# Moving the position/bias table split (PT) out of the prologue onto the token buffers xb[2], xb[3] and dmb

A Trainium2 kernel in raw Bass, reviewed for correctness before it was run.

## The reference

~~~python
import numpy as np
import jax
import jax.numpy as jnp
def _softmax(x, axis=-1):
    return jax.nn.softmax(x, axis=axis)
def _gelu(x):
    return jax.nn.gelu(x, approximate=True)
def _silu(x):
    return jax.nn.silu(x)
def _sigmoid(x):
    return jax.nn.sigmoid(x)
def _layernorm(x, axis=-1, eps=1e-05):
    m = jnp.mean(x, axis=axis, keepdims=True)
    v = jnp.var(x, axis=axis, keepdims=True)
    return (x - m) / jnp.sqrt(v + eps)
def _scatter_add(tgt, idx, src, axis=0):
    return tgt.at[idx].add(src)
def _segment_sum(src, seg, n):
    return jax.ops.segment_sum(src, seg, n)
kernel_name = 'mk_cond_resid_d2_seqx_r2_440241'
def setup_inputs(seed: int=0):
    np.random.seed(seed)
    _w = jnp.asarray
    def _rec_inputs():
        import jax
        import jax.numpy as jnp
        _rk = jax.random.key(seed)
        x = 7.22e-05 + 1 * jax.random.normal(jax.random.fold_in(_rk, 1), (4, 1024, 512), jnp.float32)
        _lenS = 1024 - jax.random.randint(jax.random.fold_in(_rk, 7), (4,), 0, max(1, 1024 // 4) + 1, jnp.int32)
        _lenS2 = 1024 - jax.random.randint(jax.random.fold_in(_rk, 8), (4,), 0, max(1, 1024 // 4) + 1, jnp.int32)
        cond_512 = 0.0061147 + 1.02565 * jax.random.normal(jax.random.fold_in(_rk, 11), (4, 256), jnp.float32)
        itok_BxS_0_999 = jax.random.randint(jax.random.fold_in(_rk, 12), (4, 1024), 0, 500, jnp.int32)
        itok_BxS_0_4 = jax.random.randint(jax.random.fold_in(_rk, 13), (4, 1024), 0, 5, jnp.int32)
        cond_64 = 0.0990542 + 1.04422 * jax.random.normal(jax.random.fold_in(_rk, 15), (4, 64), jnp.float32)
        fside_Bx32_0 = -0.136436 + 0.990155 * jax.random.normal(jax.random.fold_in(_rk, 16), (4, 32), jnp.float32)
        _validS = jnp.arange(1024)[None, :] < _lenS[:, None]
        _validS2 = jnp.arange(1024)[None, :] < _lenS2[:, None]
        _causal = jnp.tril(jnp.ones((1024, 1024), dtype=bool))
        mask_BxS_ik0 = jnp.where(jnp.broadcast_to(_validS[:, :], (4, 1024)), 0, 1).astype(jnp.int32)
        return (x, cond_512, itok_BxS_0_999, itok_BxS_0_4, cond_64, fside_Bx32_0, mask_BxS_ik0)
    x, cond_512, itok_BxS_0_999, itok_BxS_0_4, cond_64, fside_Bx32_0, mask_BxS_ik0 = _rec_inputs()
    def _L0_cond_setup():
        import jax, jax.numpy as jnp
        import numpy as np
        import math
        HEAD_NUM = 16
        EPS = 1e-08
        def modulated_linear(x, s, aff_w, aff_b, w, b):
            style = s @ aff_w.T + aff_b
            w_mod = w[None, :, :] * style[:, None, :]
            demod = jax.lax.rsqrt(jnp.sum(w_mod * w_mod, axis=2) + EPS)
            w_mod = w_mod * demod[:, :, None]
            return jnp.einsum('bni,boi->bno', x, w_mod) + b
        key = jax.random.key(seed)
        ks = jax.random.split(key, 6)
        B, N, F, S = (8, 512, 512, 256)
        return {'x': jax.random.normal(ks[0], (B, N, F), dtype=jnp.float32), 's': jax.random.normal(ks[1], (B, S), dtype=jnp.float32), 'k_aff_w': jax.random.normal(ks[2], (F, S), dtype=jnp.float32) * 0.02, 'k_aff_b': jnp.ones((F,), dtype=jnp.float32), 'k_w': jax.random.normal(ks[3], (F, F), dtype=jnp.float32) * 0.02, 'k_b': jnp.zeros((F,), dtype=jnp.float32), 'o_aff_w': jax.random.normal(ks[4], (F, S), dtype=jnp.float32) * 0.02, 'o_aff_b': jnp.ones((F,), dtype=jnp.float32), 'o_w': jax.random.normal(ks[5], (F, F), dtype=jnp.float32) * 0.02, 'o_b': jnp.zeros((F,), dtype=jnp.float32)}
    _L0_cond_all = _L0_cond_setup()
    _L0_cond_in = {k: v for k, v in _L0_cond_all.items() if k in ('k_aff_w', 'k_aff_b', 'k_w', 'k_b', 'o_aff_w', 'o_aff_b', 'o_w', 'o_b')}
    del _L0_cond_all
    def _L1_cond_setup():
        import jax, jax.numpy as jnp
        import numpy as np
        EPS = 1e-05
        def _ln(x, g, b):
            m = jnp.mean(x, axis=-1, keepdims=True)
            v = jnp.mean((x - m) ** 2, axis=-1, keepdims=True)
            return (x - m) * jax.lax.rsqrt(v + EPS) * g + b
        def _mlp_ln(s, W1, b1, W2, b2, g, b):
            h = jax.nn.silu(s @ W1 + b1) @ W2 + b2
            return _ln(h, g, b)
        key = jax.random.key(seed)
        B, S, D = (4, 1024, 512)
        MEM, NOI, RES = (256, 64, 32)
        ks = jax.random.split(key, 40)
        ki = iter(range(40))
        def nrm(shape, scale=0.02):
            return jax.random.normal(ks[next(ki)], shape, jnp.float32) * scale
        def gamma(shape):
            return jnp.ones(shape, jnp.float32) + nrm(shape)
        inp = {'x': jax.random.normal(ks[next(ki)], (B, S, D), jnp.float32), 'pathway_ids': jax.random.randint(ks[next(ki)], (B, S), 0, 500), 'compartment_ids': jax.random.randint(ks[next(ki)], (B, S), 0, 5), 'time_steps': jax.random.randint(ks[next(ki)], (B, S), 0, 5), 'scale_type': jax.random.randint(ks[next(ki)], (B, S), 0, 3), 'memory_state': jax.random.normal(ks[next(ki)], (B, MEM), jnp.float32), 'noise_state': jax.random.normal(ks[next(ki)], (B, NOI), jnp.float32), 'resource_state': jax.random.normal(ks[next(ki)], (B, RES), jnp.float32), 'pw_g': gamma((500, D)), 'pw_b': nrm((500, D)), 'cp_g': gamma((5, D)), 'cp_b': nrm((5, D)), 'tm_g': gamma((5, D)), 'tm_b': nrm((5, D)), 'ms_g': gamma((3, D)), 'ms_b': nrm((3, D)), 'mem_W1': nrm((MEM, D)), 'mem_b1': jnp.zeros((D,)), 'mem_W2': nrm((D, D)), 'mem_b2': jnp.zeros((D,)), 'mem_g': gamma((D,)), 'mem_be': jnp.zeros((D,)), 'noi_W1': nrm((NOI, D)), 'noi_b1': jnp.zeros((D,)), 'noi_W2': nrm((D, D)), 'noi_b2': jnp.zeros((D,)), 'noi_g': gamma((D,)), 'noi_be': jnp.zeros((D,)), 'res_W1': nrm((RES, D)), 'res_b1': jnp.zeros((D,)), 'res_W2': nrm((D, D)), 'res_b2': jnp.zeros((D,)), 'res_g': gamma((D,)), 'res_be': jnp.zeros((D,)), 'int_W1': nrm((6 * D, D)), 'int_b1': jnp.zeros((D,)), 'int_W2': nrm((D, D)), 'int_b2': jnp.zeros((D,)), 'int_g': gamma((D,)), 'int_be': jnp.zeros((D,)), 'aw': jnp.ones((6,), jnp.float32) / 6.0}
        return inp
    _L1_cond_all = _L1_cond_setup()
    _L1_cond_in = {k: v for k, v in _L1_cond_all.items() if k in ('pw_g', 'pw_b', 'cp_g', 'cp_b', 'tm_g', 'tm_b', 'ms_g', 'ms_b', 'mem_W1', 'mem_b1', 'mem_W2', 'mem_b2', 'mem_g', 'mem_be', 'noi_W1', 'noi_b1', 'noi_W2', 'noi_b2', 'noi_g', 'noi_be', 'res_W1', 'res_b1', 'res_W2', 'res_b2', 'res_g', 'res_be', 'int_W1', 'int_b1', 'int_W2', 'int_b2', 'int_g', 'int_be', 'aw')}
    del _L1_cond_all
    return {'x': x, 'cond_512': cond_512, 'itok_BxS_0_999': itok_BxS_0_999, 'itok_BxS_0_4': itok_BxS_0_4, 'cond_64': cond_64, 'fside_Bx32_0': fside_Bx32_0, 'mask_BxS_ik0': mask_BxS_ik0, 'L0_cond_k_aff_w': _L0_cond_in['k_aff_w'], 'L0_cond_k_aff_b': _L0_cond_in['k_aff_b'], 'L0_cond_k_w': _L0_cond_in['k_w'], 'L0_cond_k_b': _L0_cond_in['k_b'], 'L0_cond_o_aff_w': _L0_cond_in['o_aff_w'], 'L0_cond_o_aff_b': _L0_cond_in['o_aff_b'], 'L0_cond_o_w': _L0_cond_in['o_w'], 'L0_cond_o_b': _L0_cond_in['o_b'], 'L1_cond_pw_g': _L1_cond_in['pw_g'], 'L1_cond_pw_b': _L1_cond_in['pw_b'], 'L1_cond_cp_g': _L1_cond_in['cp_g'], 'L1_cond_cp_b': _L1_cond_in['cp_b'], 'L1_cond_tm_g': _L1_cond_in['tm_g'], 'L1_cond_tm_b': _L1_cond_in['tm_b'], 'L1_cond_ms_g': _L1_cond_in['ms_g'], 'L1_cond_ms_b': _L1_cond_in['ms_b'], 'L1_cond_mem_W1': _L1_cond_in['mem_W1'], 'L1_cond_mem_b1': _L1_cond_in['mem_b1'], 'L1_cond_mem_W2': _L1_cond_in['mem_W2'], 'L1_cond_mem_b2': _L1_cond_in['mem_b2'], 'L1_cond_mem_g': _L1_cond_in['mem_g'], 'L1_cond_mem_be': _L1_cond_in['mem_be'], 'L1_cond_noi_W1': _L1_cond_in['noi_W1'], 'L1_cond_noi_b1': _L1_cond_in['noi_b1'], 'L1_cond_noi_W2': _L1_cond_in['noi_W2'], 'L1_cond_noi_b2': _L1_cond_in['noi_b2'], 'L1_cond_noi_g': _L1_cond_in['noi_g'], 'L1_cond_noi_be': _L1_cond_in['noi_be'], 'L1_cond_res_W1': _L1_cond_in['res_W1'], 'L1_cond_res_b1': _L1_cond_in['res_b1'], 'L1_cond_res_W2': _L1_cond_in['res_W2'], 'L1_cond_res_b2': _L1_cond_in['res_b2'], 'L1_cond_res_g': _L1_cond_in['res_g'], 'L1_cond_res_be': _L1_cond_in['res_be'], 'L1_cond_int_W1': _L1_cond_in['int_W1'], 'L1_cond_int_b1': _L1_cond_in['int_b1'], 'L1_cond_int_W2': _L1_cond_in['int_W2'], 'L1_cond_int_b2': _L1_cond_in['int_b2'], 'L1_cond_int_g': _L1_cond_in['int_g'], 'L1_cond_int_be': _L1_cond_in['int_be'], 'L1_cond_aw': _L1_cond_in['aw']}
def reference(x, cond_512, itok_BxS_0_999, itok_BxS_0_4, cond_64, fside_Bx32_0, mask_BxS_ik0, L0_cond_k_aff_w, L0_cond_k_aff_b, L0_cond_k_w, L0_cond_k_b, L0_cond_o_aff_w, L0_cond_o_aff_b, L0_cond_o_w, L0_cond_o_b, L1_cond_pw_g, L1_cond_pw_b, L1_cond_cp_g, L1_cond_cp_b, L1_cond_tm_g, L1_cond_tm_b, L1_cond_ms_g, L1_cond_ms_b, L1_cond_mem_W1, L1_cond_mem_b1, L1_cond_mem_W2, L1_cond_mem_b2, L1_cond_mem_g, L1_cond_mem_be, L1_cond_noi_W1, L1_cond_noi_b1, L1_cond_noi_W2, L1_cond_noi_b2, L1_cond_noi_g, L1_cond_noi_be, L1_cond_res_W1, L1_cond_res_b1, L1_cond_res_W2, L1_cond_res_b2, L1_cond_res_g, L1_cond_res_be, L1_cond_int_W1, L1_cond_int_b1, L1_cond_int_W2, L1_cond_int_b2, L1_cond_int_g, L1_cond_int_be, L1_cond_aw):
    import jax
    import jax.numpy as jnp
    def _L0_cond_ref(x, s, k_aff_w, k_aff_b, k_w, k_b, o_aff_w, o_aff_b, o_w, o_b):
        import jax, jax.numpy as jnp
        import numpy as np
        import math
        HEAD_NUM = 16
        EPS = 1e-08
        def modulated_linear(x, s, aff_w, aff_b, w, b):
            style = s @ aff_w.T + aff_b
            w_mod = w[None, :, :] * style[:, None, :]
            demod = jax.lax.rsqrt(jnp.sum(w_mod * w_mod, axis=2) + EPS)
            w_mod = w_mod * demod[:, :, None]
            return jnp.einsum('bni,boi->bno', x, w_mod) + b
        B, N, F = x.shape
        H = HEAD_NUM
        D = F // H
        kx = modulated_linear(x, s, k_aff_w, k_aff_b, k_w, k_b)
        kx = kx.reshape(B, N, H, D)
        q = k = v = kx
        scores = jnp.einsum('bnhd,bnjd->bnhj', q, k) / math.sqrt(D)
        A = jax.nn.softmax(scores, axis=-1)
        out = jnp.einsum('bnhj,bnjd->bnhd', A, v).reshape(B, N, F)
        out = modulated_linear(out, s, o_aff_w, o_aff_b, o_w, o_b)
        return out
    def _L1_cond_ref(x, pathway_ids, compartment_ids, time_steps, scale_type, memory_state, noise_state, resource_state, pw_g, pw_b, cp_g, cp_b, tm_g, tm_b, ms_g, ms_b, mem_W1, mem_b1, mem_W2, mem_b2, mem_g, mem_be, noi_W1, noi_b1, noi_W2, noi_b2, noi_g, noi_be, res_W1, res_b1, res_W2, res_b2, res_g, res_be, int_W1, int_b1, int_W2, int_b2, int_g, int_be, aw):
        import jax, jax.numpy as jnp
        import numpy as np
        EPS = 1e-05
        def _ln(x, g, b):
            m = jnp.mean(x, axis=-1, keepdims=True)
            v = jnp.mean((x - m) ** 2, axis=-1, keepdims=True)
            return (x - m) * jax.lax.rsqrt(v + EPS) * g + b
        def _mlp_ln(s, W1, b1, W2, b2, g, b):
            h = jax.nn.silu(s @ W1 + b1) @ W2 + b2
            return _ln(h, g, b)
        h = _ln(x, pw_g[pathway_ids], pw_b[pathway_ids])
        h = _ln(h, cp_g[compartment_ids], cp_b[compartment_ids])
        t = _ln(x, tm_g[time_steps], tm_b[time_steps])
        m = x + _mlp_ln(memory_state, mem_W1, mem_b1, mem_W2, mem_b2, mem_g, mem_be)[:, None, :]
        n = x + _mlp_ln(noise_state, noi_W1, noi_b1, noi_W2, noi_b2, noi_g, noi_be)[:, None, :]
        r = x + _mlp_ln(resource_state, res_W1, res_b1, res_W2, res_b2, res_g, res_be)[:, None, :]
        s = _ln(x, ms_g[scale_type], ms_b[scale_type])
        w = jax.nn.softmax(aw)
        cat = jnp.concatenate([w[0] * h, w[1] * t, w[2] * m, w[3] * n, w[4] * r, w[5] * s], axis=-1)
        return _mlp_ln(cat, int_W1, int_b1, int_W2, int_b2, int_g, int_be)
    x = x + _L0_cond_ref(x, cond_512, L0_cond_k_aff_w, L0_cond_k_aff_b, L0_cond_k_w, L0_cond_k_b, L0_cond_o_aff_w, L0_cond_o_aff_b, L0_cond_o_w, L0_cond_o_b)
    x = x + _L1_cond_ref(x, itok_BxS_0_999, itok_BxS_0_4, itok_BxS_0_4, mask_BxS_ik0, cond_512, cond_64, fside_Bx32_0, L1_cond_pw_g, L1_cond_pw_b, L1_cond_cp_g, L1_cond_cp_b, L1_cond_tm_g, L1_cond_tm_b, L1_cond_ms_g, L1_cond_ms_b, L1_cond_mem_W1, L1_cond_mem_b1, L1_cond_mem_W2, L1_cond_mem_b2, L1_cond_mem_g, L1_cond_mem_be, L1_cond_noi_W1, L1_cond_noi_b1, L1_cond_noi_W2, L1_cond_noi_b2, L1_cond_noi_g, L1_cond_noi_be, L1_cond_res_W1, L1_cond_res_b1, L1_cond_res_W2, L1_cond_res_b2, L1_cond_res_g, L1_cond_res_be, L1_cond_int_W1, L1_cond_int_b1, L1_cond_int_W2, L1_cond_int_b2, L1_cond_int_g, L1_cond_int_be, L1_cond_aw)
    return x
_drawn_inputs = setup_inputs
def setup_inputs(seed=0):
    import zlib
    import numpy as np
    out = dict(_drawn_inputs(seed))
    spreads = {'L0_cond_k_aff_b': (1.0, 0.2),
     'L0_cond_k_b': (0.0, 0.1),
     'L0_cond_o_aff_b': (1.0, 0.2),
     'L0_cond_o_b': (0.0, 0.1),
     'L1_cond_mem_b1': (0.0, 0.533),
     'L1_cond_mem_b2': (0.0, 0.1),
     'L1_cond_mem_be': (0.0, 0.8),
     'L1_cond_noi_b1': (0.0, 0.414),
     'L1_cond_noi_b2': (0.0, 0.1),
     'L1_cond_noi_be': (0.0, 0.8),
     'L1_cond_res_b1': (0.0, 0.445),
     'L1_cond_res_b2': (0.0, 0.1),
     'L1_cond_res_be': (0.0, 0.8),
     'L1_cond_int_b1': (0.0, 0.1),
     'L1_cond_int_b2': (0.0, 0.1),
     'L1_cond_int_be': (0.0, 0.1),
     'L1_cond_aw': (0.1666666716337204, 0.6)}
    factors = {'fside_Bx32_0': 2.703,
     'L1_cond_pw_g': 8.0,
     'L1_cond_pw_b': 8.0,
     'L1_cond_cp_g': 8.0,
     'L1_cond_cp_b': 8.0,
     'L1_cond_tm_g': 8.0,
     'L1_cond_tm_b': 8.0,
     'L1_cond_ms_g': 8.0,
     'L1_cond_ms_b': 8.0,
     'L1_cond_mem_g': 8.0,
     'L1_cond_noi_g': 8.0,
     'L1_cond_res_W1': 2.761,
     'L1_cond_res_g': 8.0,
     'L1_cond_int_g': 5.163}
    for name, (base, spread) in spreads.items():
        noise = np.random.default_rng([zlib.crc32(name.encode()), seed]).standard_normal(out[name].shape)
        drawn = base * np.exp(spread * noise) if base else spread * noise
        out[name] = jnp.asarray(drawn.astype(out[name].dtype))
    for name, factor in factors.items():
        out[name] = (out[name] * factor).astype(out[name].dtype)
    return out
~~~

## The kernel before

This version passed the check below.

Parts that the change does not touch are left out, as marked.

~~~python
import numpy as np
import concourse.bass as bass
from concourse import mybir
from contextlib import ExitStack
F32 = mybir.dt.float32
F32R = mybir.dt.float32r
BF16 = mybir.dt.bfloat16
F16 = mybir.dt.float16
I32 = mybir.dt.int32
U32 = mybir.dt.uint32
ALU = mybir.AluOpType
ACT = mybir.ActivationFunctionType
AX = mybir.AxisListType
NG = 32
NT = 16
SCALE = 32.0 ** -0.5
NEG = -1.0e30
PROLOGUE = set("""c_eps c_z c_bd12 c_bd3 c_ids sty styl stsq wsq dmm dme dmp s3_0 s3_1 s3_2 s3_3 s3_4 s3_5
s3_6 wm ws we wd wr w6 gw mz m1 mh mh2 mt mhT m2 mv0 mv1 mv2 mv3 mv4 mv5 mv6 mv7 mu vT lz lb Pm xa wh wl
pbs""".split())
class Queues:
    def __init__(self):
# ... lines 23 to 25 left out
        self.owner = {}
    def put(self, eng, fn, key=None, needs=(), dma=False):
        waits = []
        for n in needs:
# ... lines 30 to 52 left out
def build(nc, A, out):
    Q = Queues()
    put = Q.put
    ctx = ExitStack()
    with ctx:
        def sb(name, shape, dt=F32, c=ctx):
            return c.enter_context(nc.sbuf_tensor(name, shape, dt))
# ... lines 60 to 67 left out
        GT = {n: sb("G" + n, [128, 512], BF16) for n in "ths"}
        PT = sb("PT", [128, 512], BF16)
# ... lines 70 to 74 left out
        WL = {(n, p): sb(f"W{n}{p}", [128, 4, 512], F32R) for n in ("k", "o", "2") for p in "hl"}
        NRING = 2
# ... lines 77 to 82 left out
        OH = [sb(f"OH{i}", [128, 256], BF16) for i in range(2)]
# ... lines 84 to 93 left out
        SE = sb("SE", [128, 512])
        ET = sb("ET", [128, 512])
        e12 = sb("e12", [128, 512, 2], F16)
        ahi = sb("ahi", [128, 4, 128], F32R)
        alo = sb("alo", [128, 4, 128], F32R)
        xb = [sb(f"xb{i}", [128, 512]) for i in range(4)]
        ps = {n: ctx.enter_context(nc.psum_tensor(n, [128, 512], F32))
              for n in ("acc0", "acc1", "tok0", "tok1", "xp0", "xp1")}
        att = ctx.enter_context(nc.psum_tensor("att", [128, 1024], F32))
        main = ExitStack()
        pro = ExitStack()
        with pro:
            psb = lambda n, s, d=F32: sb(n, s, d, pro)
            P = dict(
                h=psb("p_h", [128, 512]), hT=psb("p_hT", [128, 4, 128]),
                L0=psb("p_L0", [128, 4, 96]), L1=psb("p_L1", [128, 4, 96]), L2=psb("p_L2", [128, 4, 96]),
                t0=psb("p_t0", [128, 512]), t1=psb("p_t1", [128, 512]), t2=psb("p_t2", [128, 512]),
                tabT=psb("p_tabT", [128, 4, 128]),
                condT=psb("p_condT", [128, 4, 4]), abc=psb("p_abc", [128, 2, 4]),
# ... lines 113 to 121 left out
        pgb = sb("pgb", [128, 1024])
        dmb = sb("dmb", [128, 512])
        tok_n = [0]
        tok_free = [(), ()]
# ... lines 126 to 145 left out
        r_n = [0]
        r_free = {}
        r_use = {}
        def load_chunk(src, slot=None):
            if slot is None:
                slot = slots[r_n[0] % len(slots)]
                r_n[0] += 1
            name, t = slot
            n = r_use[name] = r_use.get(name, -1) + 1
            free, r_free[name] = r_free.get(name, ()), None
            put("sp", lambda e: e.dma_start(t, src), (name, n), free, dma=True)
            return name, t, (name, n)
        def mm(e, o, a, b, start=False):
            return e.matmul(o, a, b, start=start, stop=True, skip_group_check=True)
        def three(e, o, ah, al, bh, bl, start):
            mm(e, o, ah, bh, start)
            mm(e, o, ah, bl)
            return mm(e, o, al, bh)
        def consts():
            put("sp", lambda e: e.dma_start(P["condT"][:, :, :], A["condT"]), ("c_cond", 0), dma=True)
            put("act", lambda e: e.dma_start(P["abc"][:, :, :], A["affb"]), ("c_abc", 0), dma=True)
            put("act", lambda e: e.dma_start(cst[:, :], A["cst"]), ("c_cst", 0), dma=True)
            put("act", lambda e: e.dma_start(ident[:, :], A["ident"]), ("c_id", 0), dma=True)
            put("act", lambda e: e.dma_start(P["t0"][:, :], A["rows_b"]), ("c_rb", 0), dma=True)
            put("act", lambda e: e.dma_start(selT[:, :, :], A["selT"]), ("c_sel", 0), dma=True)
            put("dve", lambda e: e.memset(eps5, 1e-5), ("c_eps", 0))
            put("dve", lambda e: e.memset(P["L2"][:, :, :], 0.0), ("c_z", 0))
            put("pool", lambda e: e.memset(BD12[:, :, :, :, :].bitcast(U32), 0), ("c_bd12", 0))
            put("pool", lambda e: e.memset(BD3[:, :, :, :].bitcast(U32), 0), ("c_bd3", 0))
            put("pool", lambda e: e.memset(ids[:, :], 0), ("c_ids", 0))
        def consts2():
            put("act", lambda e: e.dma_start(maskL[:, :], A["maskL"]), ("c_mL", 0), dma=True)
            put("act", lambda e: e.dma_start(maskR[:, :], A["maskR"]), ("c_mR", 0), dma=True)
            put("act", lambda e: e.dma_start(P["aw"][:, :], A["aw"].partition_broadcast(128)), ("c_aw", 0), dma=True)
            put("act", lambda e: e.dma_start(pidx[:, :], A["pidx"]), ("c_pidx", 0), dma=True)
            put("act", lambda e: e.dma_start(P["tabT"][:, :, :], A["tabT"]), ("c_tabT", 0), dma=True)
        def consts3():
            put("sp", lambda e: e.dma_start(gint[:, :], A["int_g"].partition_broadcast(128)), ("c_gi", 0), r_free["cgi"], dma=True)
            put("sp", lambda e: e.dma_start(beint[:, :], A["int_be"].partition_broadcast(128)), ("c_be", 0), r_free["cbe"], dma=True)
        def split3(src, dst, tag, needs):
            a, b = P["t1"], P["t2"]
            p1, p2 = b[:, 0:256].bitcast(BF16), b[:, 256:512].bitcast(BF16)
            k = lambda i: (f"s3_{i}", tag)
            put("act", lambda e: e.copy(p1, src), k(0), list(needs) + [("s3_5", tag - 1)])
            put("dve", lambda e: e.tensor_tensor(src, src, p1, ALU.subtract), k(1), [k(0), *needs])
            put("dve", lambda e: e.tensor_scalar(a[:, :], p1, cst[:, 1:2], None, ALU.mult), k(2), [k(0), ("c_cst", 0), ("s3_6", tag - 1)])
            put("act", lambda e: e.copy(p2, src), k(3), [k(1)])
            put("dve", lambda e: e.tensor_tensor(src, src, p2, ALU.subtract), k(4), [k(3)])
            put("dve", lambda e: e.scalar_tensor_tensor(out=a[:, :], in0=p2, scalar=cst[:, 2:3], in1=a[:, :], op0=ALU.mult, op1=ALU.add), k(5), [k(2), k(3)])
            put("dve", lambda e: e.scalar_tensor_tensor(out=dst, in0=src, scalar=cst[:, 3:4], in1=a[:, :], op0=ALU.mult, op1=ALU.add), k(6), [k(4), k(5)])
        def bias_table():
            split3(P["t0"][:, :], biasT[:, :], 0, [("c_rb", 0)])
            r_free["ct0"] = (("s3_6", 0),)
        def g_table(n):
            name, w = (("t", 1), ("s", 5), ("h", 0))[n]
            sl, c, key = load_chunk(A["rows_" + name], w_slots[0][2 + n % 2])
            put("dve", lambda e: e.tensor_scalar(c, c, w6[:, w:w + 1], None, ALU.mult), ("gw", n), [key, ("w6", 0)])
            split3(c, GT[name][:, :], 1 + n, [("gw", n)])
            r_free[sl] = (("s3_6", 1 + n),)
        def weights_softmax():
            aw = P["aw"]
            put("dve", lambda e: e.tensor_reduce(small[:, 1:2], aw[:, :], axis=AX.X, op=ALU.max), ("wm", 0), [("c_aw", 0)])
            put("dve", lambda e: e.tensor_scalar(aw[:, :], aw[:, :], small[:, 1:2], None, ALU.subtract), ("ws", 0), [("wm", 0)])
            put("act", lambda e: e.activation(aw[:, :], aw[:, :], ACT.Exp), ("we", 0), [("ws", 0)])
            put("dve", lambda e: e.tensor_reduce(small[:, 2:3], aw[:, :], axis=AX.X, op=ALU.add), ("wd", 0), [("we", 0)])
            put("dve", lambda e: e.reciprocal(small[:, 3:4], small[:, 2:3]), ("wr", 0), [("wd", 0)])
            put("dve", lambda e: e.tensor_scalar(w6[:, :], aw[:, :], small[:, 3:4], None, ALU.mult), ("w6", 0), [("wr", 0)])
        aff_slots = ((None, None), (("cSE", SE[:, :]), ("cET", ET[:, :])))
        more_slots = [("cgi", gint[:, :]), ("cbe", beint[:, :])]
        w_slots = ((("cr0", P["r0"][:, :]), ("cr1", P["r1"][:, :]), ("cxb2", xb[2][:, :]), ("cxb3", xb[3][:, :])),
                   (("pgb0", pgb[:, 0:512]), ("pgb1", pgb[:, 512:1024]), ("cz", z[:, :]), ("ct0", P["t0"][:, :])))
        def style(L):
            nm = "ko"[L]
            s, bank, free = xp_bank()
            cs = [load_chunk(A[nm + "_affT"][st], aff_slots[L][st]) for st in range(2)]
            for kt in range(4):
                for st in range(2):
                    put("pe", lambda e, kt=kt, st=st: mm(
                        e, bank[:, kt * 4:kt * 4 + 4], cs[st][1][:, kt * 128:kt * 128 + 128], P["condT"][:, st, :], start=(kt == 0 and st == 0)),
                        ("sty", L) if (kt == 3 and st == 1) else None, [cs[st][2], ("c_cond", 0), *free])
            for c in cs:
                r_free[c[0]] = (("sty", L),)
            put("dve", lambda e: e.tensor_tensor(
                styl[:, L, :, :], bank[:, 0:16].rearrange("p (k b) -> p k b", b=4),
                P["abc"][:, L, :].unsqueeze(2).to_broadcast([128, 4, 4]), ALU.add), ("styl", L), [("sty", L), ("c_abc", 0)])
            xp_free[s] = (("styl", L),)
            put("dve", lambda e: e.tensor_tensor(P["st2"][:, L, :, :], styl[:, L, :, :], styl[:, L, :, :], ALU.mult), ("stsq", L), [("styl", L)])
        def demodulation(L):
# ... lines 234 to 236 left out
            for kt in range(4):
# ... lines 238 to 240 left out
                for ob in range(4):
                    put("pe", lambda e, y=y, kt=kt, ob=ob: mm(e, bank[:, ob * 4:ob * 4 + 4], y[:, ob * 128:ob * 128 + 128], P["st2"][:, L, kt, :], start=(kt == 0 and ob == 0)),
                        ("dmm", L * 4 + kt) if ob == 3 else None, [("wsq", L * 4 + kt), ("stsq", L), *free])
                y_free[ys] = (("dmm", L * 4 + kt),)
            dm_bank[L] = s, bank
        dm_bank = {}
        def demodulation2(L):
            s, bank = dm_bank[L]
            v = P["v"][:, L, :]
            put("dve", lambda e: e.tensor_scalar(v, bank[:, 0:16], 1e-8, None, ALU.add), ("dme", L), [("dmm", L * 4 + 3)])
            xp_free[s] = (("dme", L),)
            put("pool", lambda e: e.tensor_tensor(dmT[:, L, :], v, mh.to_broadcast([128, 16]), ALU.pow), ("dmp", L), [("dme", L), ("c_cst", 0)])
        kept = {}
        def mod_rows(b, L):
            n = b * 2 + L
            s, bank, free = xp_bank()
            for ob in range(4):
                put("pe", lambda e, ob=ob: mm(e, bank[:, ob * 128:ob * 128 + 128], dmT[:, L, ob * 4 + b:ob * 4 + b + 1].to_broadcast([128, 128]), ident[:, :], start=(ob == 0)),
                    ("dbc", n) if ob == 3 else None, [("dmp", L), ("c_id", 0), *free])
            put("act", lambda e: e.copy(dmb[:, :], bank[:, :]), ("dmb", n), [("dbc", n), ("stt", 4 * n - 1)])
            xp_free[s] = (("dmb", n),)
        def mod_load(b, L, kts):
            for kt in kts:
                mod_chunk[b, L, kt] = kept[L][kt] if b == 0 else load_chunk(A["ko"[L] + "_wT"][kt])
        mod_chunk = {}
        def mod_weights(b, L, kts):
            nm = "ko"[L]
            n = b * 2 + L
            last_use = ("A", 8 * b - 1) if L == 0 else ("O", 8 * b - 1)
            ys_ = {}
            for kt in [*kts, None]:
                if kt is not None:
# ... lines 273 to 275 left out
                    put("dve", lambda e, c=c, y=y, kt=kt: e.scalar_tensor_tensor(
                        out=y[:, :], in0=c[1], scalar=styl[:, L, kt, b:b + 1], in1=dmb[:, :], op0=ALU.mult, op1=ALU.mult),
                        ("stt", 4 * n + kt), [c[2], ("dmb", n), ("styl", L), *yf])
                    r_free[c[0]] = (("stt", 4 * n + kt),)
                    put("act", lambda e, y=y, kt=kt: e.copy(WL[nm, "h"][:, kt, :], y[:, :]), ("mwh", 4 * n + kt), [("stt", 4 * n + kt), last_use])
                kp = kts[-1] if kt is None else kt - 1
                if kp >= kts[0]:
                    ys, y = ys_[kp]
# ... lines 284 to 303 left out
        nets = [("mem", 0, (0, 1)), ("noi", 32, (2,)), ("res", 64, (3,))]
        def zeros(bank, i, needs):
            z0 = P["L2"][:, :, :].rearrange("p a b -> p (a b)")
            put("pe", lambda e: mm(e, bank[:, 0:384], z0[:, 0:128], z0, start=True), None, needs)
            put("pe", lambda e: mm(e, bank[:, 384:512], z0[:, 0:128], z0[:, 0:128]), ("mz", i))
        def mlp1():
# ... lines 310 to 318 left out
            cv = load_chunk(A["rows_v"][0])
            put("dve", lambda e: e.tensor_tensor(h[:, :], bank[:, :], cv[1], ALU.add), ("mh", 0), [("m1", 4), cv[2]])
            r_free[cv[0]] = (("mh", 0),)
            put("act", lambda e: e.activation(h[:, :], h[:, :], ACT.Silu), ("mh2", 0), [("mh", 0)])
            yield
            s, bank2, free = xp_bank()
            for kt in range(4):
# ... lines 326 to 328 left out
            xp_free[s] = (("mhT", 0),)
            yield
        def mlp2():
            h, hT = P["h"], P["hT"]
            bank = ps["acc1"]
            zeros(bank, 1, [("mh", 0)])
            for i, (n, r, _) in enumerate(nets):
                for kt in range(4):
                    sl, c, key = load_chunk(A[n + "_w2"][kt])
                    put("pe", lambda e, r=r, kt=kt, c=c: mm(e, bank[r:r + 4, :], hT[:, kt, r:r + 4], c),
                        ("m2", i * 4 + kt), [key, ("mhT", 0)])
                    r_free[sl] = (("m2", i * 4 + kt),)
                    yield
            cv = [load_chunk(A["rows_v"][j]) for j in (1, 2, 3)]
            put("dve", lambda e: e.tensor_tensor(h[:, :], bank[:, :], cv[0][1], ALU.add), ("mv0", 0), [("m2", 11), cv[0][2], ("mt", 3)])
            r_free[cv[0][0]] = (("mv0", 0),)
            table_rows(5, 2, [("mz", 1)])
            bs = small[:, 8:14]
            mv = small[:, 14:16]
            put("dve", lambda e: e.bn_stats(bs, h[:, :]), ("mv1", 0), [("mv0", 0)])
            put("dve", lambda e: e.bn_aggr(mv, bs), ("mv2", 0), [("mv1", 0)])
            put("pool", lambda e: e.tensor_tensor(small[:, 16:17], mv[:, 1:2], eps5, ALU.add), ("mv3", 0), [("mv2", 0), ("c_eps", 0)])
            put("pool", lambda e: e.tensor_tensor(small[:, 17:18], small[:, 16:17], mh, ALU.pow), ("mv4", 0), [("mv3", 0), ("c_cst", 0)])
            put("dve", lambda e: e.tensor_scalar(h[:, :], h[:, :], mv[:, 0:1], small[:, 17:18], ALU.subtract, ALU.mult), ("mv5", 0), [("mv4", 0)])
            put("dve", lambda e: e.tensor_tensor(h[:, :], h[:, :], cv[1][1], ALU.mult), ("mv6", 0), [("mv5", 0), cv[1][2]])
            r_free[cv[1][0]] = (("mv6", 0),)
            put("dve", lambda e: e.tensor_tensor(h[:, :], h[:, :], cv[2][1], ALU.add), ("mv7", 0), [("mv6", 0), cv[2][2]])
            r_free[cv[2][0]] = (("mv7", 0),)
            yield
        def mlp3():
            h, hT = P["h"], P["hT"]
# ... lines 360 to 364 left out
            xp_free[s] = (("vT", 0),)
            yield
        spec = [("m", 2, "hT", 0, 4, 64), ("n", 3, "hT", 32, 4, 64), ("r", 4, "hT", 64, 4, 64),
                ("t", 1, "tabT", 32, 5, 0), ("s", 5, "tabT", 64, 3, 32), ("h", 0, "tabT", 0, 5, 0)]
        block_of = {"h": 0, "t": 1, "m": 2, "n": 3, "r": 4, "s": 5}
        Pp = ps["acc0"]
        def LB(slot):
            if slot < 3:
                return P[f"L{slot}"][:, :, :]
            return (xb[2], xb[3], dmb)[slot - 3][:, 0:384].rearrange("p (a b) -> p a b", b=96)
        def table_rows(j, slot, free):
            name, w, src, c0, n, base = spec[j]
            t = LB(slot)
            put("pool", lambda e: e.memset(t, 0.0), ("lz", j), free)
            for rep in range(3):
                put("dve", lambda e, rep=rep: e.tensor_scalar(t[:, :, base + 8 * rep:base + n + 8 * rep], P[src][:, :, c0:c0 + n], w6[:, w:w + 1], None, ALU.mult),
                    ("lb", 3 * j + rep), [("lz", j), ("w6", 0), ("vT", 0) if src == "hT" else ("c_tabT", 0)])
        def w1_ths(j, start=False):
            name = spec[j][0]
            t = LB(j - 3)
            for kt in range(4):
                sl, c, key = load_chunk(A["int_w1"][block_of[name] * 4 + kt])
                put("pe", lambda e, kt=kt, c=c: mm(e, Pp[0:96, :], t[:, kt, :], c, start=(start and kt == 0)), ("Pm", (j - 3) * 4 + kt), [key, ("lb", 3 * j + 2)])
                rd = split_weight(c, [key], W1[name, "h"], W1[name, "l"], kt, ("pool", "dve")[kt % 2])
                r_free[sl] = (("Pm", (j - 3) * 4 + kt), *rd)
                w1_done[name] = [*w1_done.get(name, ()), *rd]
                yield
        def w1_x():
            Ls = [LB(j + 3) for j in range(3)]
            for kt in range(4):
                xacc = (P["h"], P["t1"])[kt % 2]
                for j in range(3):
                    name, w = spec[j][:2]
                    sl, c, key = load_chunk(A["int_w1"][block_of[name] * 4 + kt])
                    i = 12 + kt * 3 + j
                    put("pe", lambda e, j=j, kt=kt, c=c: mm(e, Pp[0:96, :], Ls[j][:, kt, :], c), ("Pm", i), [key, ("lb", 3 * j + 2)])
                    if j == 0:
                        put("dve", lambda e, c=c, w=w, xacc=xacc: e.tensor_scalar(xacc[:, :], c, w6[:, w:w + 1], None, ALU.mult), ("xa", 3 * kt), [key, ("mu", 3), ("s3_6", 3), *xfree[kt % 2]])
                    else:
                        put("dve", lambda e, c=c, w=w, xacc=xacc: e.scalar_tensor_tensor(out=xacc[:, :], in0=c, scalar=w6[:, w:w + 1], in1=xacc[:, :], op0=ALU.mult, op1=ALU.add),
                            ("xa", 3 * kt + j), [key, ("xa", 3 * kt + j - 1)])
                    r_free[sl] = (("Pm", i), ("xa", 3 * kt + j))
                    yield
                xfree[kt % 2] = split_weight(xacc[:, :], [("xa", 3 * kt + 2)], W1["x", "h"], W1["x", "l"], kt, "pool")
                w1_done["x"] = [*w1_done.get("x", ()), *xfree[kt % 2]]
        def table_P():
            t0 = P["t0"]
            put("sp", lambda e: e.dma_start(t0[:, :], A["rows_p"]), ("pb", 0), [("stt", 7)], dma=True)
            put("dve", lambda e: e.tensor_tensor(t0[0:96, :], t0[0:96, :], Pp[0:96, :], ALU.add), ("pbs", 0), [("pb", 0), ("Pm", 23)])
            yield
            split3(t0[:, :], PT[:, :], 4, [("pbs", 0), *xfree[1]])
            yield
        xfree = [(), ()]
        w1_done = {}
        def load_x(g):
            put("sp", lambda e: e.dma_start(xraw[:, :, :], A["xT"][g]), ("ldx", g), [("xlo", g - 1), ("xhi", g - 1)], dma=True)
        def load_tok(g):
            s = g % 4
            put("sp", lambda e: e.dma_start(xb[s][:, :], A["x"][g * 128:g * 128 + 128, :]), (f"ldt{s}", g), [(f"out{s}", g - 4), *([("Pm", 23)] if g in (2, 3) else [])], dma=True)
        def split_x(g):
            put("act", lambda e: e.copy(xhi[:, :, :], xraw[:, :, :]), ("xhi", g), [("ldx", g), ("A", g - 1)])
            put("pool", lambda e: e.tensor_tensor(xlo[:, :, :], xraw[:, :, :], xhi[:, :, :].bitcast(F32), ALU.subtract), ("xlo", g), [("xhi", g), ("ldx", g), ("A", g - 1)])
        qslot = {}
        def stage_A(g):
            s, bank, free = tok_bank()
            b = g // 8
            for kt in range(4):
                put("pe", lambda e, kt=kt: three(e, bank[:, :], xhi[:, kt, :], xlo[:, kt, :], WL["k", "h"][:, kt, :], WL["k", "l"][:, kt, :], kt == 0),
                    None, [("xhi", g), ("xlo", g), *mw_done[b, 0], *free])
            put("pe", lambda e: mm(e, bank[:, :], selT[:, 0, :], biasT[:, :]), ("A", g), [("c_sel", 0), ("s3_6", 0)])
            put("dve", lambda e: e.transpose(q[:, :].rearrange("p (t h) -> p h t", h=16), bank[:, :].rearrange("p (h t) -> p h t", h=16)),
                ("qT", g), [("A", g), ("q3", g - 1), ("q2", g - 1)])
            tok_free[s] = (("qT", g),)
        def stage_A1(g):
            put("act", lambda e: e.copy(q12[:, :, 0], q[:, :]), ("q1", g), [("qT", g), *q12_used(g)])
            put("pool", lambda e: e.tensor_tensor(q[:, :], q[:, :], q12[:, :, 0], ALU.subtract), ("qr", g), [("q1", g), ("qT", g)])
        def q12_used(g):
            return [("S", 2 * g - 1), ("VT", g - 1), ("bdq", g - 1)]
        def stage_A2(g):
            put("act", lambda e: e.copy(q12[:, :, 1], q[:, :]), ("q2", g), [("qr", g), *q12_used(g)])
            put("pool", lambda e: e.tensor_tensor(q3[:, :], q[:, :], q12[:, :, 1], ALU.subtract), ("q3", g), [("q2", g), ("S", 2 * g - 1), ("VT3", g - 1), ("bdq3", g - 1)])
        def stage_bdq(g):
            for i in range(4):
                r = slice(32 * i, 32 * i + 32)
                put("dve", lambda e, i=i, r=r: e.tensor_copy(BD12[r, :, i, :, :].rearrange("p g m t -> p g (m t)"), q12[r, :, :].rearrange("p (g m) t -> p g (m t)", g=16)),
                    ("bdq", g) if i == 3 else None, [("q1", g), ("q2", g), ("AV", 2 * g - 1), ("c_bd12", 0)])
            for i in range(4):
                r = slice(32 * i, 32 * i + 32)
                put("act", lambda e, i=i, r=r: e.copy(BD3[r, :, i, :], q3[r, :].rearrange("p (g m) -> p g m", g=16)),
                    ("bdq3", g) if i == 3 else None, [("q3", g), ("S", 2 * g - 1), ("c_bd3", 0)])
        def stage_V(g):
            put("dve", lambda e: e.transpose(v12[:, :, :].rearrange("p a b -> p (a b)").bitcast(U32), q12[:, :, :].rearrange("p a b -> p (a b)").bitcast(U32)),
# ... lines 457 to 463 left out
        def add_parts(g, stage, free):
            for h in range(2):
                c = SE[:, h * 256:h * 256 + 256]
                put("act", lambda e, h=h, c=c: e.copy(c, att_half(h, 1)), (stage + "c", 2 * g + h), [(stage, 2 * g + h), *free])
                put("dve", lambda e, h=h, c=c: e.tensor_tensor(c, att_half(h, 0), c, ALU.add), (stage + "s", 2 * g + h), [(stage + "c", 2 * g + h), *free])
        def stage_S(g):
            def run(e, j):
# ... lines 471 to 481 left out
            for h in range(2):
                v = att_half(h, 0).rearrange("p (g m) -> p g m", m=32)
                put("pe", lambda e, v=v: mm(e, v, maskL[:, :], maskR[:, :].unsqueeze(1).to_broadcast([128, 8, 32]), start=True), None,
                    [("AVs", 2 * g - 1), ("c_mL", 0), ("c_mR", 0)])
            for j in range(16):
                put("pe", lambda e, j=j: run(e, j), ("S", 2 * g + j // 8) if j % 8 == 7 else None, [("bdq", g), ("bdq3", g), ("q3", g)])
        def stage_S1(g):
            v = by_head
# ... lines 490 to 496 left out
        def stage_E(g, between=None):
            v = by_head
            put("dve", lambda e: e.transpose(ET[:, :], SE[:, :]), ("ET", g), [("exp", g), ("nT2", g - 1), ("sty", 1)])
            put("act", lambda e: e.copy(e12[:, :, 0], ET[:, :]), ("e1", g), [("ET", g), ("bde", g - 1)])
            put("dve", lambda e: e.tensor_reduce(den, v(SE), axis=AX.X, op=ALU.add), ("den", g), [("exp", g)])
            if between is not None:
                between()
            put("dve", lambda e: e.tensor_tensor(e12[:, :, 1], ET[:, :], e12[:, :, 0], ALU.subtract), ("e2", g), [("e1", g), ("ET", g), ("bde", g - 1)])
            put("dve", lambda e: e.reciprocal(rden, den), ("rden", g), [("den", g), ("norm", g - 1)])
            for i in range(4):
                r = slice(32 * i, 32 * i + 32)
                put("dve", lambda e, i=i, r=r: e.tensor_copy(BD12[r, :, i, :, :].rearrange("p g m t -> p g (m t)").bitcast(F16), e12[r, :, :].rearrange("p (g m) t -> p g (m t)", g=16)),
                    ("bde", g) if i == 3 else None, [("e1", g), ("e2", g), ("S", 2 * g + 1)])
        def stage_AV(g):
            def run(e, j):
# ... lines 512 to 574 left out
        def gather(g):
            off = bass.IndirectOffsetOnAxis(ap=pidx[:, g:g + 1].bitcast(U32), axis=0)
            put("pool", lambda e: e.indirect_dma_start(pgb[:, :], None, A["pw"], off), ("gat", g), [("uTr", g - 1), ("v2", g - 1), ("c_pidx", 0), ("stt", 5)], dma=True)
        def xpose(g, src, needs, key):
            s, bank, free = xp_bank()
            for c in range(4):
# ... lines 581 to 626 left out
        pr = {}
        def product2(g, name, src, srckey, slot, freekeys):
            s, bank = pr[name, g]
            ys, y, yf = y_buf()
            yv = y[:, :].rearrange("p (c t) -> p c t", c=4)
            put("dve", lambda e: e.tensor_tensor(yv, src, bank[:, :].rearrange("p (c t) -> p c t", c=4), ALU.mult), ("prod_" + name, g), [("G" + name, g), srckey, *yf])
            xp_free[s] = (("prod_" + name, g),)
            h = half(g)
# ... lines 635 to 644 left out
        def stage_W1(k, name, pair, js=(0, 1)):
            acc = ps[f"acc{pair}"]
            o = op[slot_of[name]]
            needs = [(f"o{name}h", 2 * k + 1), (f"o{name}l", 2 * k + 1), *w1_done[name]]
            for j in js:
                m = 2 * pair + j
                dst = acc[:, j * 256:j * 256 + 256]
                ms = slice(m * 128, m * 128 + 128)
                if name == "x":
                    put("pe", lambda e, j=j, dst=dst, ms=ms: mm(e, dst, PT[:, ms], OH[k % 2][:, :], start=(j == 0)), None,
                        [("sil", 2 * (k - 1) + pair), ("oh", k), ("s3_6", 4), ("mv0", 0)])
                for kt in range(4):
                    put("pe", lambda e, kt=kt, dst=dst, ms=ms: three(e, dst, W1[name, "h"][:, kt, ms], W1[name, "l"][:, kt, ms], o["h"][:, kt, :], o["l"][:, kt, :], False),
                        (f"W1{name}{pair}", k) if (j == 1 and kt == 3) else None, needs)
        def stage_silu(k, pair):
            ys, y, yf = y_buf()
# ... lines 661 to 683 left out
        def stage_W2b(g):
# ... lines 685 to 688 left out
            put("dve", lambda e: e.bn_aggr(mv3, st3), ("a3", g), [("b3", g), ("w", g - 1)])
            put("pool", lambda e: e.tensor_tensor(rs3[:, 0:1], mv3[:, 1:2], eps5, ALU.add), ("r3a", g), [("a3", g), ("r3", g - 1)])
            put("pool", lambda e: e.tensor_tensor(rs3[:, 1:2], rs3[:, 0:1], mh, ALU.pow), ("r3", g), [("r3a", g), ("fin", g - 1)])
            ys, y, yf = y_buf()
            put("dve", lambda e: e.scalar_tensor_tensor(out=y[:, :], in0=bank[:, :], scalar=mv3[:, 0:1], in1=gint[:, :], op0=ALU.subtract, op1=ALU.mult),
                ("w", g), [("a3", g), ("c_gi", 0), *yf])
            tok_free[s] = (("w", g),)
            w_tile[g] = ys, y
        w_tile = {}
        def stage_out(g):
            xs = xb[g % 4]
            ys, y = w_tile[g]
            put("dve", lambda e: e.scalar_tensor_tensor(out=xs[:, :], in0=y[:, :], scalar=rs3[:, 1:2], in1=xs[:, :], op0=ALU.mult, op1=ALU.add),
                ("fin", g), [("w", g), ("r3", g), ("xbe", g)])
            y_free[ys] = (("fin", g),)
            put("sp", lambda e: e.dma_start(out[g * 128:g * 128 + 128, :], xs[:, :]), (f"out{g % 4}", g), [("fin", g)], dma=True)
        pro_end = []
        def tables():
            yield from mlp1()
            table_rows(3, 0, [])
            table_rows(4, 1, [])
            yield from mlp2()
            yield from w1_ths(3, start=True)
            yield from mlp3()
            yield from w1_ths(4)
            g_table(2)
            for j in range(3):
                table_rows(j, 3 + j, [("s3_6", 3), ("stt", 7)])
            yield from w1_ths(5)
            yield from w1_x()
            yield from w2_weights()
            yield from table_P()
        work = tables()
        def steps(n):
            for _ in range(n):
                next(work, None)
        def last_out(g):
            stage_out(g)
            for n in (g + 3, g + 4):
                if n < NG:
                    load_tok(n)
        all_kt = range(4)
        consts()
        style(0)
        demodulation(0)
        demodulation2(0)
        load_x(0)
        consts2()
        split_x(0)
        bias_table()
        mod_rows(0, 0)
        mod_load(0, 0, all_kt)
        mod_weights(0, 0, all_kt)
        one_hot(0)
        one_hot2(0)
        slots[:] = [*more_slots, *slots, *w_slots[0][0:2]]
        steps(5)
        weights_softmax()
        stage_A(0)
        steps(1)
        style(1)
        stage_A1(0)
# ... lines 751 to 754 left out
        for g in range(2):
            load_tok(g)
        g_table(0)
        stage_bdq(0)
        stage_V(0)
        split_x(1)
        for k in range(NT + 1):
# ... lines 762 to 765 left out
            this_mod = front and k and a % 8 == 0
            mod = ((a + 2) // 8, 0) if next_mod else (a // 8, 1) if this_mod else None
            if front:
                if next_mod:
# ... lines 770 to 785 left out
                if not back:
                    demodulation2(1)
                stage_E(a, (lambda: stage_t(pb)) if back else None)
                stage_A2(b)
                if k > 1:
                    last_out(pb - 2)
                if more:
                    load_x(a + 2)
            else:
                stage_x1T(pb)
                stage_x1T2(pb)
# ... lines 797 to 820 left out
            if front:
# ... lines 822 to 827 left out
                if back:
                    stage_u(pb)
                else:
                    mod_rows(0, 1)
                    mod_load(0, 1, all_kt)
# ... lines 833 to 838 left out
            if not back:
                steps(5)
            else:
                stage_W1(k - 1, "t", 1, (0,))
            if front:
# ... lines 844 to 860 left out
            if back:
                stage_W1(k - 1, "t", 1, (1,))
                product(pa, "h")
                stage_h(pa)
            else:
                steps(3)
            if front:
# ... lines 868 to 884 left out
                stage_S(b)
                stage_S1(b)
                stage_max(b)
                stage_v2(a)
                if more:
                    stage_A1(a + 2)
            if back:
                stage_W1(k - 1, "s", 0)
            if not back:
                steps(4)
            if front:
                stage_E(b)
                stage_u(a)
                if more:
                    if not k:
                        load_x(b + 2)
                    stage_A2(a + 2)
                    split_x(b + 2)
            if not back:
                steps(4)
                stage_AV(b)
                stage_nT(b)
                steps(3)
                stage_aTr(b)
                stage_alo(b)
                stage_bdq(a + 2)
                steps(3)
                stage_V(a + 2)
                stage_O(b)
                steps(100)
                pro_end.extend([("Pm", 23), ("s3_6", 4), ("wl", nw[0] - 1), ("wh", nw[0] - 1), ("wl", nw[0] - 2), *r_free["cr0"], *r_free["cr1"], ("dmp", 1)])
                slots[:] = slots[2:4]
                consts3()
                load_tok(2)
                load_tok(3)
                stage_zT(a)
                stage_uT(a)
                gather(b)
                product(a, "t")
                stage_t(a)
                stage_x1T(a)
                stage_x1T2(a)
                stage_xbe(a)
                continue
            if back:
                stage_W1(k - 1, "s", 1)
            if front:
                stage_zT(a)
            if back:
                stage_W1(k - 1, "h", 0)
                stage_silu(k - 1, 0)
                stage_silu2(k - 1, 0)
                stage_W1(k - 1, "h", 1, (0,))
            if front:
                stage_AV(b)
            if back:
                stage_W1(k - 1, "h", 1, (1,))
                stage_silu(k - 1, 1)
                stage_silu2(k - 1, 1)
            if front:
                product(a, "t")
                stage_t(a)
                stage_nT(b)
                stage_uT(a)
                gather(b)
            if back:
                stage_W2a(pa)
                if not front:
                    stage_W2a(pb)
                stage_W2b(pa)
                if front:
# ... lines 956 to 976 left out
        for s in range(4):
            put("sp", None, None, [(f"out{s}", NG - 4 + s)])
        sems = {n: ctx.enter_context(nc.semaphore("s_" + n)) for n in Q.count}
        block = ctx.enter_context(nc.Block())
        @block.sync
        def _(e):
            Q.emit("sp", e, sems)
        @block.tensor
        def _(e):
# ... lines 986 to 995 left out
def kernel(**inp):
    import ml_dtypes
    import concourse.bacc as bacc
    from concourse.bass_utils import run_bass_kernel_spmd
    bf = ml_dtypes.bfloat16
    get = lambda n: np.asarray(inp[n])
# ... lines 1002 to 1030 left out
    arr["rows_p"] = rows((64, np.tile(L1("int_b1"), (4, 1))))
    arr["rows_v"] = np.stack([rows(*[(32 * i, np.tile(L1(n + t), (4, 1))) for i, n in enumerate(("mem", "noi", "res"))], times=1)
# ... lines 1033 to 1062 left out
    A = {n: nc.dram_tensor("in_" + n, a.shape, mybir.dt.from_np(a.dtype), kind="ExternalInput").ap() for n, a in arr.items()}
    out = nc.dram_tensor("out", (4096, 512), F32, kind="ExternalOutput").ap()
# ... lines 1065 to 1068 left out
~~~

## The change

The summed table behind PT no longer finishes inside the prologue's scratch memory. `table_P` now only adds the PSUM sum to the loaded rows and leaves the result in `xb[2]`. The three-way bf16 split runs later as `table_P2`, with `xb[3]` and `dmb` as its room. The main-phase tensors that reuse the prologue's memory can then start after `pbs`, without waiting for the whole split, and the first token loads into `xb[2]` and `xb[3]` wait for the split instead.

~~~diff
--- before.py
+++ after.py
@@ -181,10 +181,10 @@
             put("act", lambda e: e.dma_start(P["tabT"][:, :, :], A["tabT"]), ("c_tabT", 0), dma=True)
         def consts3():
             put("sp", lambda e: e.dma_start(gint[:, :], A["int_g"].partition_broadcast(128)), ("c_gi", 0), r_free["cgi"], dma=True)
             put("sp", lambda e: e.dma_start(beint[:, :], A["int_be"].partition_broadcast(128)), ("c_be", 0), r_free["cbe"], dma=True)
-        def split3(src, dst, tag, needs):
-            a, b = P["t1"], P["t2"]
+        def split3(src, dst, tag, needs, room=None):
+            a, b = room or (P["t1"], P["t2"])
             p1, p2 = b[:, 0:256].bitcast(BF16), b[:, 256:512].bitcast(BF16)
             k = lambda i: (f"s3_{i}", tag)
             put("act", lambda e: e.copy(p1, src), k(0), list(needs) + [("s3_5", tag - 1)])
             put("dve", lambda e: e.tensor_tensor(src, src, p1, ALU.subtract), k(1), [k(0), *needs])
@@ -409,19 +409,19 @@
                 w1_done["x"] = [*w1_done.get("x", ()), *xfree[kt % 2]]
         def table_P():
             t0 = P["t0"]
             put("sp", lambda e: e.dma_start(t0[:, :], A["rows_p"]), ("pb", 0), [("stt", 7)], dma=True)
-            put("dve", lambda e: e.tensor_tensor(t0[0:96, :], t0[0:96, :], Pp[0:96, :], ALU.add), ("pbs", 0), [("pb", 0), ("Pm", 23)])
-            yield
-            split3(t0[:, :], PT[:, :], 4, [("pbs", 0), *xfree[1]])
-            yield
+            put("dve", lambda e: e.tensor_copy(xb[2][96:128, :], t0[96:128, :]), None, [("pb", 0), ("Pm", 23)])
+            put("dve", lambda e: e.tensor_tensor(xb[2][0:96, :], t0[0:96, :], Pp[0:96, :], ALU.add), ("pbs", 0), [("pb", 0), ("Pm", 23)])
+        def table_P2():
+            split3(xb[2][:, :], PT[:, :], 4, [("pbs", 0)], (xb[3], dmb))
         xfree = [(), ()]
         w1_done = {}
         def load_x(g):
             put("sp", lambda e: e.dma_start(xraw[:, :, :], A["xT"][g]), ("ldx", g), [("xlo", g - 1), ("xhi", g - 1)], dma=True)
         def load_tok(g):
             s = g % 4
-            put("sp", lambda e: e.dma_start(xb[s][:, :], A["x"][g * 128:g * 128 + 128, :]), (f"ldt{s}", g), [(f"out{s}", g - 4), *([("Pm", 23)] if g in (2, 3) else [])], dma=True)
+            put("sp", lambda e: e.dma_start(xb[s][:, :], A["x"][g * 128:g * 128 + 128, :]), (f"ldt{s}", g), [(f"out{s}", g - 4), *([("s3_6", 4)] if g in (2, 3) else [])], dma=True)
         def split_x(g):
             put("act", lambda e: e.copy(xhi[:, :, :], xraw[:, :, :]), ("xhi", g), [("ldx", g), ("A", g - 1)])
             put("pool", lambda e: e.tensor_tensor(xlo[:, :, :], xraw[:, :, :], xhi[:, :, :].bitcast(F32), ALU.subtract), ("xlo", g), [("xhi", g), ("ldx", g), ("A", g - 1)])
         qslot = {}
@@ -716,9 +716,9 @@
                 table_rows(j, 3 + j, [("s3_6", 3), ("stt", 7)])
             yield from w1_ths(5)
             yield from w1_x()
             yield from w2_weights()
-            yield from table_P()
+            yield table_P()
         work = tables()
         def steps(n):
             for _ in range(n):
                 next(work, None)
@@ -911,18 +911,19 @@
                 steps(3)
                 stage_V(a + 2)
                 stage_O(b)
                 steps(100)
-                pro_end.extend([("Pm", 23), ("s3_6", 4), ("wl", nw[0] - 1), ("wh", nw[0] - 1), ("wl", nw[0] - 2), *r_free["cr0"], *r_free["cr1"], ("dmp", 1)])
+                pro_end.extend([("Pm", 23), ("pbs", 0), ("s3_6", 3), ("wl", nw[0] - 1), ("wh", nw[0] - 1), ("wl", nw[0] - 2), *r_free["cr0"], *r_free["cr1"], ("dmp", 1)])
                 slots[:] = slots[2:4]
                 consts3()
-                load_tok(2)
-                load_tok(3)
                 stage_zT(a)
                 stage_uT(a)
                 gather(b)
                 product(a, "t")
                 stage_t(a)
+                table_P2()
+                load_tok(2)
+                load_tok(3)
                 stage_x1T(a)
                 stage_x1T2(a)
                 stage_xbe(a)
                 continue
~~~

## The check

The check is the build for the chip, then a run in the instruction-level simulator with its race detector on. The run must end, and the outputs must be finite and agree with the reference within bounds. The ways it can end:

A. it passes
B. a data race: two accesses to the same memory (SBUF, PSUM or DRAM) that nothing orders, a PSUM bank conflict among them
C. a semaphore race: a wait that different increments can meet, or an increment or clear that is not ordered with a wait and can change what the wait sees
D. deadlock or hang: instructions wait on each other for ever, whether the build finds the cycle, the simulator stops, or the run times out
E. NaN or inf turns up in an output or on the way
F. wrong values: finite, but they differ from the reference by more than the check allows
G. a read of memory that was never written or still holds another tile's data, or an access out of bounds
H. the build refuses the kernel: no space, an operand or instruction that the hardware rules do not allow, or a check of the builder such as low-precision accumulation
I. the chip stops the program with an error

## The review, before the run

**xb[2], the new home of the sum.** Earlier users are the chunk slot `cxb2` (a kept weight, then `g_table` 0 and 2) and `LB(3)`, which PE reads in `w1_x`.
- Both new DVE writes wait for `("Pm", 23)`, the last PE read. The chunk uses end at `("s3_6", 3)`, earlier on DVE.
- Rows 96:128 and 0:96 over all 512 columns cover the tile, so nothing stale or unwritten reaches `split3`.
- The copy of rows 96:128 has no key. The next DVE operation carries `pbs`, and the queue is in order. `stage_bdq` already does this: four DVE copies, only `i == 3` keyed, read by PE.
- Partition starts 96 (32 rows) and 0 (96 rows) are legal. The add takes one PSUM input, as before.

**xb[3] as `a`.** PE's reads of `LB(4)` end before `Pm` 23. The first new write, `s3_2` on DVE, follows `pbs` in the same queue, so it comes after that wait.

**dmb as `b`.** Its old readers are `stt` 4..7 on DVE and PE through `LB(5)`. ACT's first write, `s3_0`, waits for `pbs`. That lies behind `Pm` 23 directly and behind `stt` 7 through the `pb` DMA's need.
- The next overwrite is `mod_rows` for batch 1, n = 2. It names only `("dbc", 2)` and `("stt", 7)`, not `s3_5`. It belongs to the `next_mod` trip, around k = 3.
- By then ACT has waited for later DVE results, for example `("ET", g)` before `e1`. In-order DVE completion puts the reads of `p1` and `p2` before those, so the order holds transitively.

**Token loads.** `load_tok(2)` and `load_tok(3)` now need `("s3_6", 4)` and are enqueued after `table_P2()`. `s3_6` follows every ACT and DVE access to `xb[2]` and `xb[3]`: `s3_1` waits for `s3_0`, `s3_4` for `s3_3`, and `s3_6` for both chains. `last_out` first loads tiles 4 and 5, so no earlier call reaches these two.

**Prologue memory.** `pro_end` trades `("s3_6", 4)` for `("pbs", 0)` and `("s3_6", 3)`.
- `t0` is last read by the copy and the add, closed by `pbs`.
- `t2` is last used by split tag 3.
- `t1` and `h` are also `xacc` in `w1_x`, read by ACT (`wh`) and Pool (`wl`). The old split waited for `xfree[1]`, so its `s3_6` covered those reads. Now `("wh", nw-1)`, `("wl", nw-1)` and `("wl", nw-2)` cover them.
- This is the place that deserves the least trust. It holds if the last two `wl` entries include Pool. `w2_weights` is not shown, but listing two consecutive `wl` entries fits the alternating `("pool", "dve")[kt % 2]` of `w1_ths`. Later Pool work covers the earlier Pool reads.

**PT and acc0.** The only shown PT reader is `stage_W1` "x", first run at k = 1, and it needs `("s3_6", 4)`. That same wait keeps PE from overwriting `acc0` before the add has read it.

**Deadlock.** SP blocks on `s3_6` 4 at `load_tok(2)`. The DVE and ACT work ahead of the split (`product`, `stage_t` and before) uses only keys enqueued earlier. Nothing there needs `ldt2` or `ldt3`. Tag 4 still follows tag 3.

**Generator.** `table_P` is now a plain function. `yield table_P()` runs it and then yields, and `steps(100)` reaches it before `pro_end.extend`.

**Semaphores.** No new key name appears. Each `s3_*` name and `pbs` stays on its engine, and the increment count is unchanged.

**Shapes and numerics.** `xb[3]` and `dmb` are [128, 512] fp32, and the halves of `dmb` bitcast to 512 bf16 columns as `t2` did. The arithmetic is unchanged. No SBUF allocation is added.

Chances: A 86%, B 6%, C 1%, D 2%, E 1%, F 2%, G 1%, H 1%, I 0%.
Forecast: A

## The result

The version passed the check.

## Which parts matter

Each of these was run through the same check:

- the change without its part at lines 423 to 423 (from `put("sp", lambda e: e.dma_start(xb[s][:, :], A["x"][g * 128:g * 128 + `) of the kernel before: failed with a data race ("RaceCondition: Single-core race (core 0) / WRITE(xb2) without proper synchronization with prior op WRITE(xb2) which is DVE instruction #166, but this WRITE is only synchronized with DVE instructions through #165. The current op is SDMA packets on HWDGE queue of SP (qSPDynamicHW) engines 0,1,2,3,4,5,6,7,8,9,10,11,12,13,14,15 (#79 on engine 0). / Prior Instruction I-12825 : DVE TensorCopy wait:S[s_pro_pe]>=60 out=[dt.float32@xb2_set+49152:[[512, 32], [1, 512]]] in=[dt.float32@p_t0_set+49152:[[512, 32], [1, 512]]] ")

## Why

The change moves the work of `PT` into `xb[2]`, `xb[3]` and `dmb`. Each was in use before and is used again after, so each needs an order on both sides. The version passed with the race detector on.

**Token loads, the one place a run decides.** `load_tok` for g = 2 and 3 now waits for `("s3_6", 4)` instead of `("Pm", 23)`. Before the change, PE was the last prologue user of `xb[2]` and `xb[3]` as `LB(3)` and `LB(4)`, so `Pm` 23 was enough. After it, `tensor_copy(xb[2][96:128, :], t0[96:128, :])` itself waits for `Pm` 23.

The DMA and the new writes would then be released by the same PE event, with nothing between them. The run with the old wait failed just so: "WRITE(xb2) without proper synchronization", against DVE instruction #166, ordered only "through #165". The prior instruction is that TensorCopy. Moving the `load_tok` calls behind `table_P2()` in the code did not help, because SP and DVE are separate queues.

**Why `s3_6` is enough.** It is the last step of the split. It needs `k(4)` and `k(5)`; `k(4)` follows `k(3)`, `k(3)` follows `k(1)`, and `k(1)` follows `k(0)`. So it stands behind ACT's reads of `xb[2]`, DVE's updates of `xb[2]` and `xb[3]`, and the reads of `dmb`.

**The write without a key.** The copy of rows 96:128 has key `None`. The add into rows 0:96 follows it on DVE and carries `pbs`, and ACT's `s3_0` reads all 128 rows after `pbs`. Queue order joins the two. Had the keyed add been put first, `pbs` would not stand behind the copy; not run.

**`dmb`.** ACT first writes it as `p1` in `s3_0`, behind `pbs` and so behind `Pm` 23, after PE's reads of `LB(5)`. Its `stt` reads are covered by `("stt", 7)` on the `pb` DMA. The next `dmb` copy in `mod_rows` names only `dbc` and `stt`, not the split. By then ACT has waited for later DVE results such as `("ET", g)` before `e1`. The pass shows that some order exists; no run isolates this chain.

**Prologue memory.** `pro_end` now lists `("pbs", 0)` and `("s3_6", 3)`. `t0` is last read by the copy and the add, and `t2` last used by split 3. `t1` is still an accumulator in `w1_x`, and the old split waited for its readers through `xfree[1]`. Other entries of `pro_end`, such as the `wh` and `wl` ones, must now cover them. The pass shows that some order exists in this program; dropping an entry was not run.

**`acc0` and `PT`.** The x part of `stage_W1` needs `("s3_6", 4)`, which stands behind both the write of `PT` and the add's read of `Pp`.

**Progress.** SP blocks at `load_tok(2)` until the split ends. The split is put before it, and its needs are `pbs`, its own earlier steps, `c_cst` and the steps of split 3, all put earlier. The run ended.

**Values.** All 128 rows of `xb[2]` are written, the room has the same shape and dtype as `t1` and `t2`, and the arithmetic is unchanged.

Not settled: which parts other than the `load_tok` wait are needed, and how much slack the transitive orders have, since parts of the queue code and the loop are left out.

## On a chip

The keyless copy relies on the add's completion implying its own. The Trainium skill's "VectorE: DVE Perf Modes" page supports this: by its model an instruction whose input starts in another quadrant than the last read is held until earlier Vector work has finished, and the add starts at partition 0 after a copy at 96. No chip run is shown.

## The review in hindsight

The forecast was right. The step that decided it is under "Token loads": `load_tok(2)` and `load_tok(3)` "now need `("s3_6", 4)`", and `s3_6` "follows every ACT and DVE access to `xb[2]` and `xb[3]`", traced through `s3_0`, `s3_1`, `s3_3` and `s3_4`. The run with the old wait failed at that spot, on `xb2`.

The remark on the copy without a key was right too. That copy is the instruction the race report names, though the race there comes from the load's old wait and not from the missing key.

One weakness is in emphasis. The review did not say that the old `Pm` 23 wait had become too weak because the new writes wait for the same event. It placed the least trust in `pro_end` instead. That place passed and no run isolates it, so the doubt there was reasonable and stays untested.

## What to carry to other kernels

When scratch work moves into a buffer that is loaded later, check that the load waits for a step that stands behind every access of that work. A wait for the buffer's former last reader may no longer be enough, because the new work may be released by the same event. Putting the load later in the code does not by itself order the two when they run on different queues. When a step leaves a buffer, look also for orders it used to carry for other readers, as `xfree[1]` did here.
